# A change to a kernel

A Trainium2 kernel in raw Bass. Each change is traced through the code before it is run; then its result is given, and at the end why.

## The inputs

From the reference program:

~~~python
kernel_name = 'mk_xattn_seq_d4_seqx_r8_bd66a8'
~~~

The reference program's inputs, by name, type and shape:

~~~text
x: float32 [2, 256, 256]
ctx_2048: float32 [2, 512, 256]
mask_BxS2_ik0: int32 [2, 512]
mask_BxS2_bf1: bool [2, 512]
L0_xattn_q_w: float32 [256, 256]
L0_xattn_q_b: float32 [256]
L0_xattn_kv_w: float32 [256, 512]
L0_xattn_kv_b: float32 [512]
L0_xattn_out_w: float32 [256, 256]
L0_xattn_out_b: float32 [256]
L0_xattn_postnorm_w: float32 [256]
L0_xattn_mlp_w1: float32 [256, 1024]
L0_xattn_mlp_b1: float32 [1024]
L0_xattn_mlp_w2: float32 [1024, 256]
L0_xattn_mlp_b2: float32 [256]
L1_xattn_ln1_scale: float32 [256]
L1_xattn_ln1_offset: float32 [256]
L1_xattn_wq1: float32 [256, 2048]
L1_xattn_bq1: float32 [2048]
L1_xattn_wk1: float32 [256, 2048]
L1_xattn_bk1: float32 [2048]
L1_xattn_wv1: float32 [256, 2048]
L1_xattn_bv1: float32 [2048]
L1_xattn_wo1: float32 [2048, 256]
L1_xattn_bo1: float32 [256]
L1_xattn_bias_k1: float32 [1, 1, 16, 128]
L1_xattn_bias_v1: float32 [1, 1, 16, 128]
L1_xattn_ln2_scale: float32 [256]
L1_xattn_ln2_offset: float32 [256]
L1_xattn_wq2: float32 [256, 2048]
L1_xattn_bq2: float32 [2048]
L1_xattn_wk2: float32 [256, 2048]
L1_xattn_bk2: float32 [2048]
L1_xattn_wv2: float32 [256, 2048]
L1_xattn_bv2: float32 [2048]
L1_xattn_wo2: float32 [2048, 256]
L1_xattn_bo2: float32 [256]
L1_xattn_bias_k2: float32 [1, 1, 16, 128]
L1_xattn_bias_v2: float32 [1, 1, 16, 128]
L1_xattn_ln_mlp_scale: float32 [256]
L1_xattn_ln_mlp_offset: float32 [256]
L1_xattn_w_fc1: float32 [256, 1024]
L1_xattn_b_fc1: float32 [1024]
L1_xattn_w_fc2: float32 [1024, 256]
L1_xattn_b_fc2: float32 [256]
L2_xattn_Wq: float32 [256, 256]
L2_xattn_Wk: float32 [256, 256]
L2_xattn_Wv: float32 [256, 256]
L2_xattn_Wo: float32 [256, 256]
L2_xattn_ln_gamma: float32 [256]
L2_xattn_ln_beta: float32 [256]
L2_xattn_gate: float32 [1]
L3_xattn_ln1_w: float32 [256]
L3_xattn_ln1_b: float32 [256]
L3_xattn_q_w: float32 [256, 256]
L3_xattn_q_b: float32 [256]
L3_xattn_k_w: float32 [256, 256]
L3_xattn_k_b: float32 [256]
L3_xattn_v_w: float32 [256, 256]
L3_xattn_v_b: float32 [256]
L3_xattn_cproj_w: float32 [256, 256]
L3_xattn_cproj_b: float32 [256]
L3_xattn_ln2_w: float32 [256]
L3_xattn_ln2_b: float32 [256]
L3_xattn_fc_w: float32 [256, 1024]
L3_xattn_fc_b: float32 [1024]
L3_xattn_proj_w: float32 [1024, 256]
L3_xattn_proj_b: float32 [256]
~~~

## The kernel

This version passes the check below. Parts that the changes do not touch are left out, as marked.

~~~python
from contextlib import ExitStack
import numpy as np
from concourse import mybir
F32 = mybir.dt.float32
F32R = mybir.dt.float32r
I32 = mybir.dt.int32
U8 = mybir.dt.uint8
ALU = mybir.AluOpType
ACT = mybir.ActivationFunctionType
AX = mybir.AxisListType
P = 128
B = 2
Q = 256
S = 512
D = 256
KT = D // P
ROWS = B * Q
RT = ROWS // P
CT = B * S // P
H = 16
DN = D // H
# ... lines 22 to 24 left out
PAIRS = H // 2
MASKED = -float(2 ** 100)
def padded(h):
    return 32 * (h // 4) + h % 4
def raw(ap):
    return ap.bitcast(F32)
class Ring:
    def __init__(self, banks, sem, name):
        self.banks = banks
        self.n = len(banks)
        self.full = sem(f"{name}_full")
# ... lines 36 to 53 left out
def load_table(nc, keep, function):
    nc.scalar.activation(keep["nowhere"][:, :], keep["ident"][:, 0:1], function)
class Chain:
    def __init__(self, engine, done):
        self.engine, self.done, self.count = engine, done, 0
# ... lines 59 to 62 left out
def row_statistics(nc, link, rows, tiles, stats, moments, shifted, eps, centred):
    for t in range(tiles):
        last = nc.vector.bn_stats(stats[:, t, :], rows[:, t, :])
        if t == tiles - 1:
            link(last)
    for t in range(tiles):
        last = nc.vector.bn_aggr(moments[:, t, :], stats[:, t, :])
        if t == tiles - 1:
            link(last)
    if not centred:
        link(nc.vector.tensor_tensor(shifted[:, 0:tiles], moments[:, 0:tiles, 0], moments[:, 0:tiles, 0], ALU.mult))
        link(nc.vector.tensor_tensor(shifted[:, 0:tiles], shifted[:, 0:tiles], moments[:, 0:tiles, 1], ALU.add))
        return nc.vector.tensor_scalar(shifted[:, 0:tiles], shifted[:, 0:tiles], eps, None, ALU.add)
    return nc.vector.tensor_scalar(shifted[:, 0:tiles], moments[:, 0:tiles, 1], eps, None, ALU.add)
class Phase:
# ... lines 78 to 87 left out
    def sb(self, name, shape, dt=F32):
        return self.ctx.enter_context(self.nc.sbuf_tensor(f"{self.name}_{name}", shape, dt))
    def hilo(self, name, shape):
        return self.sb(name + "_hi", shape, F32R), self.sb(name + "_lo", shape, F32R)
    def psum(self, n):
        return [self.ctx.enter_context(self.nc.psum_tensor(f"{self.name}_bank{i}", [P, 512], F32)) for i in range(n)]
# ... lines 94 to 97 left out
        return Ring(banks, self.sem, "ring")
    def block(self):
        return self.ctx.enter_context(self.nc.Block())
def transpose_context(nc, io, keep):
    with Phase(nc, "prep") as ph:
        ctx_rows = ph.sb("ctx_rows", [P, CT, D])
        ring = ph.ring(ph.psum(4))
        loaded, cleared, ident_ready = ph.sem("loaded"), ph.sem("cleared"), ph.sem("ident_ready")
# ... lines 106 to 113 left out
        def _(pool):
            nc.gpsimd.memset(keep["ident"][:, :], 0.0).then_inc(cleared, 1)
            pool.wait_ge(cleared, 1)
            nc.gpsimd.affine_select(out=keep["ident"][:, :], in_=keep["ident"][:, :], compare_op=ALU.not_equal, fill=1.0,
                                    base=0, pattern=[[-1, P]], channel_multiplier=1).then_inc(ident_ready, 1)
        @block.tensor
        def _(pe):
            pe.wait_ge(loaded, 32)
            pe.wait_ge(ident_ready, 1)
            for job, (_, rows, kt, t0) in enumerate(jobs):
                ring.wait_bank(pe, job)
                for t in range(4):
                    last = nc.tensor.transpose(ring.bank(job)[:, t * P:(t + 1) * P],
                                               rows[:, t0 + t, kt * P:(kt + 1) * P], keep["ident"][:, :])
                last.then_inc(ring.full, 1)
        @block.scalar
        def _(act):
            for job, (to, _, kt, t0) in enumerate(jobs):
                act.wait_ge(ring.full, job + 1)
                nc.scalar.copy(to[0][:, kt, t0 * P:t0 * P + 512], ring.bank(job)[:, :]).then_inc(ring.hi_done, 1)
        @block.vector
        def _(dve):
            for job, (to, _, kt, t0) in enumerate(jobs):
                dve.wait_ge(ring.hi_done, job + 1)
                nc.vector.tensor_tensor(to[1][:, kt, t0 * P:t0 * P + 512], ring.bank(job)[:, :],
                                        raw(to[0][:, kt, t0 * P:t0 * P + 512]), ALU.subtract).then_inc(ring.freed_by(job), 1)
def narrow_attention(nc, io, keep, cfg):
    name, nk, queries, sources = cfg["name"], cfg["nk"], cfg["queries"], cfg["keys"]
    nkt = nk // P
    extra = nk - S
    quads = H // 4
    units = B * quads
    OCTETS = B * KT
    with Phase(nc, name) as ph:
# ... lines 148 to 150 left out
        out_bias = ph.sb("out_bias", [P, D])
        gate = ph.sb("gate", [P, 1])
        q_parts = ph.sb("q_parts", [P, 2, KT, ROWS], F32R)
        qT = [q_parts[:, part, :, :] for part in range(2)]
        kT_at = nc.sbuf_base
        assert kT_at % 32 == 0
        kT = ph.hilo("kT", [P, KT, B * nk])
# ... lines 158 to 167 stand in the diff
        stage = flat[:, 0:5 * 512].rearrange("p (i n) -> p i n", i=5)
        if cfg["bias_values"]:
            wide_parts = [nc.alloc_sbuf_tensor_at(f"{name}_wide_wo{i}", [P, heads, D], F32, offset=at)
                          for i, (heads, at) in enumerate(((2 * KT * B * nk // D, kT_at), (2 * KT * ROWS // D, keep["latT_at"])))]
            wide_at = [(i, h) for i, part in enumerate(wide_parts) for h in range(part.shape[1])]
            def wide_wo(at):
                return wide_parts[wide_at[at][0]][:, wide_at[at][1], :]
            wide_cols = ph.sb("wide_cols", [P, 2, 4, H])
            spread = ph.sb("spread", [P, 2, H, 32])
            wide_loaded, cols_loaded, spread_clear, spread_ready = ph.sem("wide_loaded"), ph.sem("cols_loaded"), ph.sem("spread_clear"), ph.sem("spread_ready")
        mask_raw = flat[0:1, 5 * 512:5 * 512 + B * S].bitcast(cfg["mask_dtype"])[:, 0:B * S]
        neg_max, row_sum, inverse = (ph.sb(n, [P, small_slots]) for n in ("neg_max", "row_sum", "inverse"))
        attended = [ph.sb("attended_hi", [P, quads, ROWS], F32R), q_parts[:, :, :, :].rearrange("p s k n -> p (s k) n")]
        mask_row = attended[0][0:1, :, :].rearrange("o k n -> o (k n)")[:, 0:B * nk].rearrange("o (b n) -> o b n", b=B)
        slot_width = -(-nk // 512) * 512
        score_banks = score_slots * slot_width // 512
        banks = ph.psum(8 - score_banks)
        scores = ph.ctx.enter_context(nc.psum_tensor(f"{name}_scores", [P, score_slots, slot_width], F32))
        ring = ph.ring(banks)
        q_dram = nc.dram_tensor(f"{name}_q_dram", [OCTETS, 8, DN, 3, Q], F32).ap()
        k_dram = nc.dram_tensor(f"{name}_k_dram", [OCTETS, 8, DN, 3, nk], F32).ap()
        Q_PARTS, K_PARTS = (0, 1, 0), (0, 0, 1)
        mask_dram = nc.dram_tensor(f"{name}_mask_dram", [1, B, nk], F32).ap()
# ... lines 191 to 194 left out
        zeroed, padding_set, mask_ready, gate_ready = ph.sem("zeroed"), ph.sem("padding_set"), ph.sem("mask_ready"), ph.sem("gate_ready")
        cleared = [ph.sem(f"cleared{i}") for i in range(2)]
        stack_loaded = [ph.sem(f"stack_loaded{i}") for i in range(2)]
        scores_full, max_done, exp_done = ph.sem("scores_full"), ph.sem("max_done"), ph.sem("exp_done")
        inverse_done, normed, dve_done, bias_ready = ph.sem("inverse_done"), ph.sem("normed"), ph.sem("dve_done"), ph.sem("bias_ready")
# ... lines 200 to 204 left out
        key_jobs = {(mt, b): [("k", mt, b, c0, n) for c0, n in ([(0, S)] + ([(S, extra)] if extra else []))]
                    for mt in range(KT) for b in range(B)}
        front = ["rows"] * (KT if cfg["rows"] else 0) + key_jobs[0, 0] + [("q", 0)] + key_jobs[1, 0] + [("q", 1)] + \
                key_jobs[0, 1] + key_jobs[1, 1]
        parts = NormParts(ph, cfg["lnp"]) if cfg["rows"] else None
# ... lines 210 to 212 left out
        tj = 2 * nkt // 4
        HEADS = units * 4
        def key_source(part, kt, b, c0, n):
            src, per = (sources[0], S) if c0 < S else (sources[1], extra)
            at = b * per + (c0 if c0 < S else c0 - S)
            return src[part][:, kt, at:at + n]
        LAG = 3 if nk == S else 2
        def product_before(t):
            return t // 4 - 1 if t % 4 == 1 and t >= 4 else None
        BIAS_UNIT = 2
        order = []
        for t in range(HEADS):
            if product_before(t) is not None:
                order.append(("V", product_before(t), 0))
                if cfg["bias_values"] and product_before(t) == BIAS_UNIT:
# ... lines 228 to 233 stand in the diff
        o0 = u0 + len(order)
        by_act = lambda g, c: c % 2 == 0
        unit_copies = lambda unit: [job_of["T", 4 * unit + j, c] for j in range(4) for c in range(tj)]
        @block.sync
        def _(sp):
            for i in WEIGHTS:
                sp.dma_start(stage[:, i, :], io[cfg["w"]][:, i, :]).then_inc(loaded[i], 16)
# ... lines 241 to 252 left out
            def write(o):
                b, kt = divmod(o, KT)
                ring.wait_evacuated(sp, front.index(key_jobs[kt, b][-1]))
                for c, part in enumerate(K_PARTS):
                    heads = k_dram[o, :, :, c, :].rearrange("h r n -> (h r) n")
                    sp.dma_start(heads, raw(kT[part][:, kt, b * nk:(b + 1) * nk])).then_inc(written[o], 16)
                if o == 0:
                    sp.wait_ge(mask_ready, 1)
                    sp.dma_start(mask_dram, raw(mask_row[:, :, :])).then_inc(mask_written, 16)
                ring.wait_evacuated(sp, front.index(("q", kt)))
                for c, part in enumerate(Q_PARTS):
                    heads = q_dram[o, :, :, c, :].rearrange("h r n -> (h r) n")
                    sp.dma_start(heads, raw(qT[part][:, kt, b * Q:(b + 1) * Q])).then_inc(written[o], 16)
            for o in range(OCTETS):
                b, kt, r = o // KT, o % KT, o % 2
                if o == 0:
                    write(o)
# ... lines 270 to 276 stand in the diff
                    sp.wait_ge(scores_full, 16 * (o - 1))
                for a in range(2):
                    row = 64 * a + 48
                    sp.dma_start(raw(k_stack[r][row:row + 1, :, :]),
                                 mask_dram[0:1, b:b + 1, :].broadcast_to([1, 4, nk])).then_inc(stack_loaded[r], 16)
                sp.wait_ge(written[o], 96)
# ... lines 283 to 289 stand in the diff
                    sp.wait_ge(ring.full, u0)
                    rows = [io[f"L1_wo{i + 1}"].rearrange("(h p) n -> p h n", p=P) for i in range(2)]
                    for part, to in enumerate(wide_parts):
                        n0 = wide_at.index((part, 0))
                        for i in range(2):
                            h0, h1 = max(n0 - i * H, 0), min(n0 + to.shape[1] - i * H, H)
                            if h0 < h1:
                                sp.dma_start(to[:, h0 + i * H - n0:h1 + i * H - n0, :], rows[i][:, h0:h1, :]).then_inc(wide_loaded, 16)
        stack_dmas = 6
        @block.gpsimd
        def _(pool):
            if parts and not parts.plain:
                parts.root(nc, pool)
                pool.wait_ge(parts.rstd_ready, 1)
            if extra:
                nc.gpsimd.memset(raw(mask_row[:, :, S:nk]), 0.0).then_inc(padding_set, 1)
            pool.wait_ge(mask_ready, 1)
            for r in range(2):
                if r:
                    padding = v[:, :, :].rearrange("p t (h d) -> p t h d", d=32)[:, :, :, DN:32]
# ... lines 310 to 320 stand in the diff
            for m in range(2 * HEADS):
                slot, small = m % probs_slots, m % small_slots
                pool.wait_ge(inverse_done, m // 2 + 1)
                nc.gpsimd.tensor_scalar(probs[:, slot, :], probs[:, slot, :], inverse[:, small:small + 1], 1.0,
                                        ALU.mult, ALU.mult).then_inc(normed, 1)
        @block.tensor
        def _(pe):
            for job, item in enumerate(front):
                if item == "rows":
# ... lines 330 to 338 left out
                for kt in range(KT):
                    if kind == "q":
                        out, moving, weight = ring.bank(job)[:, :], [t[:, kt, :] for t in queries], wq
                    else:
                        b, c0, n = item[2:]
                        out, moving, weight = ring.bank(job)[:, 0:n], [key_source(part, kt, b, c0, n) for part in range(2)], wk
                    last = product3(nc, out, [t[:, kt, mt * P:(mt + 1) * P] for t in weight], moving, kt == 0, kt == KT - 1)
                last.then_inc(ring.full, 1)
            for i, (b, t0) in enumerate(v_jobs):
# ... lines 348 to 355 left out
                last.then_inc(ring.full, 1)
            def values_of_bias():
                job = job_of["B", 0, 0]
                pe.wait_ge(spread_ready, 1)
                pe.wait_ge(wide_loaded, 16 * 3)
                ring.wait_bank(pe, job)
                for i in range(2):
                    for c in range(4):
                        for j in range(4):
                            h = 4 * j + c
                            last = nc.tensor.matmul(ring.bank(job)[32 * j:32 * j + 32, i * D:(i + 1) * D], spread[:, i, h, :],
# ... lines 367 to 380 stand in the diff
                ring.wait_bank(pe, job)
                b, quad = divmod(unit, quads)
                for back in range(ring.n):
                    ring.wait_evacuated(pe, unit_copies(unit)[-1 - back])
                for kt in range(nkt):
                    for j in range(4):
                        g = 4 * unit + j
                        moving = probsT[:, g % TSLOTS, :].rearrange("p (t k n) -> p t k n", t=2, k=nkt)[:, :, kt, :]
                        last = nc.tensor.matmul(ring.bank(job)[32 * j:32 * j + 32, 0:Q],
                                                v[:, b * nkt + kt, 32 * (4 * quad + j):32 * (4 * quad + j) + 32],
                                                moving, start=kt == 0, stop=kt == nkt - 1)
                last.then_inc(ring.full, 1)
            for g in range(HEADS + LAG):
                t = g - LAG
                if g < HEADS:
                    octet, e = divmod(g, 8)
# ... lines 397 to 410 stand in the diff
                        if cfg["bias_values"] and product_before(t) == BIAS_UNIT:
                            values_of_bias()
                    transpose_head(t)
            product_v(units - 1)
            pe.wait_ge(w_lo, 5)
            for t in range(RT):
                job, own = o0 + t, quads * (t // 2 + 1) - 1
                if t == 0:
                    ring.wait_evacuated(pe, job_of["V", own, 0])
                if t == 2:
                    ring.wait_evacuated(pe, job_of["V", own - 1, 0])
                ring.wait_bank(pe, job)
                for quad in range(quads):
                    if t == 2 and quad == quads - 1:
                        ring.wait_evacuated(pe, job_of["V", own, 0])
                    last = product3(nc, ring.bank(job)[:, 0:D], [x[:, quad, t * P:(t + 1) * P] for x in attended],
                                    [x[:, quad, :] for x in wo], quad == 0, quad == quads - 1)
                last.then_inc(ring.full, 1)
        def projected(item):
            if item[0] == "q":
                return [t[:, item[1], :] for t in qT], ROWS, item[1]
            kind, mt, b, c0, n = item
            return [t[:, mt, b * nk + c0:b * nk + c0 + n] for t in kT], n, 2 + mt
        @block.scalar
        def _(act):
# ... lines 436 to 444 left out
            for job, item in enumerate(front):
                if item == "rows":
                    continue
                out, n, column = projected(item)
                act.wait_ge(ring.full, job + 1)
# ... lines 450 to 457 left out
            act.wait_ge(padding_set, 2 if extra else 1)
            for i, (b, t0) in enumerate(v_jobs):
                job = v0 + i
                act.wait_ge(ring.full, job + 1)
                for t in range(2):
                    last = nc.scalar.copy(v[:, b * nkt + t0 + t, :].rearrange("p (h d) -> p h d", h=H)[:, :, 0:DN],
                                          ring.bank(job)[:, t * D:(t + 1) * D].rearrange("p (h d) -> p h d", h=H))
                last.then_inc(ring.freed_by(job), 1)
            def evacuate(t):
                if product_before(t) is not None:
                    high_v(product_before(t))
                    if cfg["bias_values"] and product_before(t) == BIAS_UNIT:
                        job = job_of["B", 0, 0]
                        act.wait_ge(ring.full, job + 1)
                        nc.scalar.copy(keep["bias_values"][:, :, :].rearrange("h i n -> h (i n)"),
                                       ring.bank(job)[:, :]).then_inc(ring.freed_by(job), 1)
                for c in range(tj):
                    if by_act(t, c):
                        job = job_of["T", t, c]
                        act.wait_ge(ring.full, job + 1)
                        nc.scalar.copy(probsT[:, t % TSLOTS, c * 512:(c + 1) * 512],
                                       ring.bank(job)[:, :]).then_inc(ring.freed_by(job), 1)
            def high_v(unit):
# ... lines 481 to 483 left out
                b, quad = divmod(unit, quads)
                act.wait_ge(ring.full, job + 1)
                nc.scalar.activation(attended[0][:, quad, b * Q:(b + 1) * Q], ring.bank(job)[:, 0:Q], ACT.Identity,
                                     bias=bias[:, 4 + quad:5 + quad]).then_inc(ring.hi_done, 1)
            for g in range(HEADS + LAG):
                if g < HEADS:
                    for m in (2 * g, 2 * g + 1):
# ... lines 491 to 497 stand in the diff
                if g >= LAG:
                    evacuate(g - LAG)
            high_v(units - 1)
        @block.vector
        def _(dve):
            link = Chain(dve, dve_done)
            if parts:
# ... lines 505 to 508 left out
            for n, i in enumerate(WEIGHTS[:3]):
                dve.wait_ge(w_hi, n + 1)
                nc.vector.scalar_tensor_tensor(w[1][i], stage[:, i, :], 1.0 if i else cfg["scale"], raw(w[0][i]),
                                               ALU.mult, ALU.subtract).then_inc(w_lo, 1)
                if n == 0:
                    dve.wait_ge(bias_loaded, 16)
                    nc.vector.tensor_scalar(bias[:, 0:2], bias[:, 0:2], cfg["scale"], None, ALU.mult).then_inc(bias_ready, 1)
                    dve.wait_ge(mask_loaded, 16)
                    if extra:
                        dve.wait_ge(padding_set, 1)
                    nc.vector.tensor_scalar(mask_row[0:1, :, 0:S], mask_raw[0:1, :].rearrange("o (b s) -> o b s", b=B), 0.0, MASKED,
                                            ALU.is_equal, ALU.mult).then_inc(mask_ready, 1)
# ... lines 521 to 523 left out
            def low(job, nth, out, col, n):
                dve.wait_ge(ring.hi_done, nth + 1)
                nc.vector.scalar_tensor_tensor(out[1], ring.bank(job)[:, 0:n], bias[:, col:col + 1], raw(out[0]),
                                               ALU.add, ALU.subtract).then_inc(ring.freed_by(job), 1)
            for job, item in enumerate(front):
                if item == "rows":
# ... lines 530 to 532 left out
            for n, i in enumerate(WEIGHTS[3:], 3):
                dve.wait_ge(w_hi, n + 1)
                nc.vector.tensor_tensor(w[1][i], stage[:, i, :], raw(w[0][i]), ALU.subtract).then_inc(w_lo, 1)
            if cfg["bias_values"]:
                dve.wait_ge(cols_loaded, 32)
                dve.wait_ge(spread_clear, 1)
                for i in range(2):
                    for c in range(4):
                        last = nc.vector.tensor_tensor(spread[:, i, c:H:4, c], wide_cols[:, i, 3, c:H:4],
                                                       wide_cols[:, i, 2, c:H:4], ALU.subtract)
                last.then_inc(spread_ready, 1)
            def low_v(unit):
# ... lines 545 to 548 left out
                low(job_of["V", unit, 0], v0 + unit, [t[:, quad, b * Q:(b + 1) * Q] for t in attended], 4 + quad, Q)
            for g in range(HEADS + LAG):
                t = g - LAG
                if g < HEADS:
                    for m in (2 * g, 2 * g + 1):
                        small = m % small_slots
                        dve.wait_ge(scores_full, m + 1)
                        nc.vector.tensor_reduce(neg_max[:, small:small + 1], slot_scores(m), AX.X, ALU.max,
                                                negate=True).then_inc(max_done, 1)
                if 1 <= g <= HEADS:
                    dve.wait_ge(exp_done, 2 * g)
                    small = (2 * g - 2) % small_slots
# ... lines 561 to 570 stand in the diff
                        low_v(product_before(t))
                    for c in range(tj):
                        if not by_act(t, c):
                            job = job_of["T", t, c]
                            dve.wait_ge(ring.full, job + 1)
                            nc.vector.tensor_copy(probsT[:, t % TSLOTS, c * 512:(c + 1) * 512],
                                                  ring.bank(job)[:, :]).then_inc(ring.freed_by(job), 1)
# ... lines 578 to 580 left out
            for t in range(RT):
                last = nc.vector.tensor_tensor(keep["x"][:, t, :] if cfg["in_place"] else keep["sum"][:, t, :],
                                               keep["x"][:, t, :], out_bias[:, :], ALU.add)
            link(last)
            low_v(units - 1)
            for t in range(RT):
                job = o0 + t
                rows = (keep["x"] if cfg["in_place"] else keep["sum"])[:, t, :]
                dve.wait_ge(ring.full, job + 1)
                nc.vector.scalar_tensor_tensor(rows, ring.bank(job)[:, 0:D], gate[:, 0:1] if cfg["gated"] else 1.0, rows,
                                               ALU.mult, ALU.add).then_inc(ring.freed_by(job), 1)
class NormParts:
    def __init__(self, ph, lnp, tiles=RT, first=0, tag="", place=None):
        sb = place or ph.sb
# ... lines 595 to 601 left out
        self.normed = sb(tag + "normed", [P, tiles, D])
# ... lines 603 to 620 left out
    def statistics(self, nc, link, rows, eps, centred):
        if self.plain:
            return
        row_statistics(nc, link, rows, self.tiles, self.stats, self.moments, self.shifted, eps,
                       centred).then_inc(self.shifted_ready, 1)
    def apply(self, nc, dve, rows, centred):
# ... lines 627 to 629 left out
        for t in range(self.tiles):
            mean = self.moments[:, t, 0:1] if centred else 0.0
            last = nc.vector.tensor_scalar(self.normed[:, t, :], rows[:, t, :], mean, self.rstd[:, t:t + 1],
                                           ALU.subtract, ALU.mult)
        last.then_inc(self.normed_ready, 1)
    def normalise(self, nc, dve, link, rows, eps, centred):
        self.statistics(nc, link, rows, eps, centred)
        self.apply(nc, dve, rows, centred)
    def transpose(self, nc, pe, ring, keep):
        if not self.plain:
            pe.wait_ge(self.normed_ready, 1)
        rows = keep["x"] if self.plain else self.normed
        for job, (kt, t0) in enumerate(self.jobs, self.first):
            ring.wait_bank(pe, job)
            for t in range(4):
                last = nc.tensor.transpose(ring.bank(job)[:, t * P:(t + 1) * P],
                                           rows[:, t0 + t, kt * P:(kt + 1) * P], keep["ident"][:, :])
            last.then_inc(ring.full, 1)
    def scale(self, nc, act, ring):
        if not self.plain:
            act.wait_ge(self.cols_loaded, 16)
        for job, (kt, t0) in enumerate(self.jobs, self.first):
            act.wait_ge(ring.full, job + 1)
# ... lines 653 to 658 left out
    def split(self, nc, dve, link, ring, out):
        for job, (kt, t0) in enumerate(self.jobs, self.first):
            hi, lo, whole = (t[:, kt, t0 * P:t0 * P + 512] for t in (*out, self.whole))
            dve.wait_ge(ring.hi_done, job + 1)
            link(nc.vector.tensor_copy(hi, whole))
            nc.vector.tensor_tensor(lo, whole, raw(hi), ALU.subtract).then_inc(ring.freed_by(job), 1)
def mlp(nc, io, keep, cfg):
    with Phase(nc, cfg["name"]) as ph:
# ... lines 667 to 678 left out
        ring = ph.ring(ph.psum(4))
# ... lines 680 to 685 left out
        rows = keep[cfg["rows"]]
# ... lines 687 to 718 left out
        def _(pe):
            parts.transpose(nc, pe, ring, keep)
            for m in range(FT):
# ... lines 722 to 730 left out
                last.then_inc(ring.full, 1)
            if cfg["context"]:
                context.transpose(nc, pe, ring, keep)
            if fold:
                ring.wait_bank(pe, fold_job)
                fold.multiply(nc, pe, ring.bank(fold_job)).then_inc(ring.full, 1)
            pe.wait_ge(w_lo, 8)
            for t in range(RT):
                if fold and t == RT - 1:
                    ring.wait_evacuated(pe, fold_job)
                    ring.wait_bank(pe, turn_job)
                    fold.turn(nc, ring.bank(turn_job), keep["ident"][:, :]).then_inc(ring.full, 1)
# ... lines 743 to 749 left out
                last.then_inc(ring.full, 1)
        @block.scalar
        def _(act):
# ... lines 753 to 759 left out
            for m in range(FT):
                job = up0 + m
                act.wait_ge(ring.full, job + 1)
# ... lines 763 to 768 left out
            if fold:
                act.wait_ge(ring.full, fold_job + 1)
                nc.scalar.copy(fold.rows[:, :], ring.bank(fold_job)[:, :]).then_inc(ring.freed_by(fold_job), 1)
                act.wait_ge(ring.full, turn_job + 1)
# ... lines 773 to 776 left out
        def _(dve):
            link = Chain(dve, parts.dve_done)
            parts.normalise(nc, dve, link, rows, cfg["eps"], cfg["centred"])
            for i in range(8):
                dve.wait_ge(w_hi, i + 1)
                nc.vector.tensor_tensor(w[1][:, i, :], stage[:, i, :], raw(w[0][:, i, :]), ALU.subtract).then_inc(w_lo, 1)
                if i == 3:
                    parts.split(nc, dve, link, ring, hT)
            dve.wait_ge(small_loaded, 32)
            for t in range(RT):
                last = nc.vector.tensor_tensor(keep["x"][:, t, :], keep["x"][:, t, :], b2[:, :], ALU.add)
            link(last)
            for m in range(FT):
                job = up0 + m
                dve.wait_ge(ring.hi_done, up0 + m + 1)
                link(nc.vector.tensor_copy(hidden[0][:, m, :], activated[:, m % 4, :]))
                nc.vector.tensor_tensor(hidden[1][:, m, :], activated[:, m % 4, :], raw(hidden[0][:, m, :]),
# ... lines 794 to 804 left out
            for t in range(RT):
                job = down_job(t)
                dve.wait_ge(ring.full, job + 1)
                nc.vector.tensor_tensor(keep["x"][:, t, :], ring.bank(job)[:, 0:D], keep["x"][:, t, :],
                                        ALU.add).then_inc(ring.freed_by(job), 1)
class BiasKeyFold:
    def __init__(self, ph):
        self.wq = [ph.sb(f"fold_wq{i}", [P, H, D]) for i in range(2)]
        self.cols = [ph.sb(f"fold_cols{i}", [P, 4, H]) for i in range(2)]
        self.spread = ph.sb("fold_spread", [P, 2, H, 32])
        self.rows = ph.sb("fold_rows", [P, 2 * D])
# ... lines 816 to 823 left out
    def spread_keys(self, nc, dve):
        dve.wait_ge(self.cols_loaded, 32)
        dve.wait_ge(self.clear, 1)
        for i in range(2):
            for c in range(4):
                last = nc.vector.tensor_copy(self.spread[:, i, c:H:4, c], self.cols[i][:, 1, c:H:4])
# ... lines 830 to 840 left out
    def turn(self, nc, bank, ident):
        for x in range(2 * KT):
            last = nc.tensor.transpose(bank[:, x * P:(x + 1) * P], self.rows[:, x * P:(x + 1) * P], ident)
        return last
def wide_attentions(nc, io, keep):
# ... lines 846 to 850 left out
    SK = S // P
# ... lines 852 to 861 left out
    with Phase(nc, name) as ph:
# ... lines 863 to 866 left out
        k = [ph.hilo(f"k{j}", [P, 2, B * S]) for j in range(2)]
        v = [ph.hilo(f"v{j}", [P, CT, 2 * DW]) for j in range(2)]
        cols = [ph.sb(f"cols{i}", [P, 4, H]) for i in range(LAYERS)]
        bk = [ph.sb(f"bk{i}", [P, H]) for i in range(LAYERS)]
        out_bias = [ph.sb(f"out_bias{i}", [P, D]) for i in range(LAYERS)]
        bias_product = [ph.sb(f"bias_product{i}", [P, H]) for i in range(LAYERS)]
        probs = ph.sb("probs", [P, 2, 2, S])
        probsT = [ph.hilo(f"probsT{j}", [P, 2 * SK * P]) for j in range(2)]
        attended = [ph.hilo(f"attended{j}", [P, Q]) for j in range(2)]
        top, neg_max, bias_shifted = ph.sb("top", [P, 2]), ph.sb("neg_max", [P, 2, 2]), ph.sb("bias_shifted", [P, 2, 2])
# ... lines 877 to 887 left out
        job_of, n = {}, 0
# ... lines 889 to 920 left out
        sums = ph.ctx.enter_context(nc.psum_tensor(f"{name}_sums", [P, RT, D], F32))
        ring = ph.ring(banks)
        loaded, small_loaded = [ph.sem(f"loaded{j}") for j in range(2)], ph.sem("small_loaded")
        pool_done, w_ready, wo_ready = ph.sem("pool_done"), ph.sem("w_ready"), ph.sem("wo_ready")
        cols_scaled, out_done, scores_full = ph.sem("cols_scaled"), ph.sem("out_done"), ph.sem("scores_full")
        max_done, exp_done, normed, dve_done = ph.sem("max_done"), ph.sem("exp_done"), ph.sem("normed"), ph.sem("dve_done")
# ... lines 927 to 952 left out
        def _(pool):
            link = Chain(pool, pool_done)
# ... lines 955 to 957 left out
            for p in range(ALL):
                j = p % 2
                if p:
                    pool.wait_ge(loaded[j], 16 * (p // 2 + p % 2))
                    link(nc.gpsimd.tensor_scalar(stage[j][:, 0:512], stage[j][:, 0:512], scale, 1.0, ALU.mult, ALU.mult))
                    if p >= 2:
                        pool.wait_ge(ring.full, last_projection(p - 2) + 1)
# ... lines 965 to 975 left out
                nc.gpsimd.tensor_tensor(wo[j][1][:, :, :].rearrange("p h n -> p (h n)"), part,
                                        raw(wo[j][0][:, :, :]).rearrange("p h n -> p (h n)"), ALU.subtract).then_inc(wo_ready, 1)
        @block.tensor
        def _(pe):
            def project(p, item):
# ... lines 981 to 997 left out
                last.then_inc(ring.full, 1)
            def score(g):
                j, hh, b, h = unit(g)
                if g:
                    pe.wait_ge(exp_done, 3 * g - 1)
# ... lines 1003 to 1006 left out
                last.then_inc(scores_full, 1)
            def transposes(g):
                for qt in range(2):
                    job = job_of["T", g, qt]
                    pe.wait_ge(normed, 2 * g + qt + 1)
# ... lines 1012 to 1015 left out
                    last.then_inc(ring.full, 1)
            def product_v(g):
                j, hh, b, h = unit(g)
                job = job_of["V", g]
                ring.wait_evacuated(pe, job_of["T", g, 0])
                ring.wait_evacuated(pe, job_of["T", g, 1])
# ... lines 1022 to 1026 left out
                last.then_inc(ring.full, 1)
# ... lines 1028 to 1037 left out
            def bias_probabilities(layer):
# ... lines 1039 to 1041 left out
                    last = nc.tensor.transpose(ring.bank(job)[:, t * P:(t + 1) * P], bias_probs[:, t, :], keep["ident"][:, :])
                last.then_inc(ring.full, 1)
# ... lines 1044 to 1049 left out
            def queries(layer):
# ... lines 1051 to 1066 left out
                last.then_inc(ring.full, 1)
# ... lines 1068 to 1115 left out
        def _(act):
            load_table(nc, keep, ACT.Exp)
            def high(job, out, column, n=512):
                act.wait_ge(ring.full, job + 1)
# ... lines 1120 to 1130 left out
            for layer in range(LAYERS):
# ... lines 1132 to 1140 left out
                act.wait_ge(ring.full, job + 1)
                nc.scalar.mul(keep["bias_scores"][:, :, :].rearrange("p t h -> p (t h)"), ring.bank(job)[:, 0:RT * H],
                              scale).then_inc(ring.hi_done, 1)
                for gl in range(GL + 1):
# ... lines 1145 to 1149 left out
                    if gl < GL:
                        act.wait_ge(max_done, g + 1)
                        for qt in range(2):
                            nc.scalar.activation(probs[:, g % 2, qt, :], scores[:, qt, :], ACT.Exp, bias=neg_max[:, g % 2, qt:qt + 1],
                                                 accum_out=row_sum[:, g % 2, qt:qt + 1]).then_inc(exp_done, 1)
                        nc.scalar.activation(bias_prob[:, g % 2, :], bias_shifted[:, g % 2, :], ACT.Exp).then_inc(exp_done, 1)
                        for item in share(p + 1, u):
                            high(job_of[p + 1, item], destination(p + 1, item)[0], bias_of(p + 1, item))
                    else:
                        job = job_of["bias", layer]
                        act.wait_ge(ring.full, job + 1)
# ... lines 1161 to 1165 left out
        def _(dve):
            link = Chain(dve, dve_done)
            highs = [0]
            def low(job, out, column, n=512):
# ... lines 1170 to 1172 left out
                if column is None:
                    nc.vector.tensor_tensor(out[1], source, raw(out[0]), ALU.subtract).then_inc(ring.freed_by(job), 1)
# ... lines 1175 to 1177 left out
            def low_weights(n, c):
                dve.wait_ge(first_hi, n)
                part = np.s_[:, c * 512:(c + 1) * 512]
                nc.vector.scalar_tensor_tensor(w[0][1][part], stage[0][part], 1.0 if c else scale, raw(w[0][0][part]),
                                               ALU.mult, ALU.subtract).then_inc(first_lo, 1)
            def split_norm(layer):
                norm = parts[layer]
                for job, (kt, t0) in enumerate(norm.jobs, norm.first):
# ... lines 1186 to 1189 left out
                    nc.vector.tensor_tensor(lo, whole, raw(hi), ALU.subtract).then_inc(ring.freed_by(job), 1)
            for layer in range(LAYERS):
# ... lines 1192 to 1199 left out
                if layer == 0:
# ... lines 1201 to 1203 left out
                    for i in range(LAYERS):
                        link(nc.vector.tensor_tensor(bias_product[i][:, :], cols[i][:, 0, :], cols[i][:, 1, :], ALU.mult))
                        nc.vector.tensor_scalar(cols[i][:, 0, :], cols[i][:, 0, :], scale, None, ALU.mult).then_inc(cols_scaled, 1)
# ... lines 1207 to 1225 left out
                for gl in range(GL + 1):
# ... lines 1227 to 1229 left out
                    if gl < GL:
                        j, hh, b, h = unit(g)
                        dve.wait_ge(scores_full, g + 1)
# ... lines 1233 to 1235 left out
                        nc.vector.tensor_tensor(bias_shifted[:, s, :], keep["bias_scores"][:, 2 * b:2 * b + 2, h], neg_max[:, s, :],
                                                ALU.add).then_inc(max_done, 1)
# ... lines 1238 to 1240 left out
                    if gl < GL:
                        dve.wait_ge(exp_done, 3 * (g + 1))
# ... lines 1243 to 1245 left out
                        for qt in range(2):
                            nc.vector.tensor_scalar(probs[:, s, qt, :], probs[:, s, qt, :], inverse[:, qt:qt + 1], None,
                                                    ALU.mult).then_inc(normed, 1)
# ... lines 1249 to 1256 left out
def program(nc, io):
    with ExitStack() as ctx:
        def sb(name, shape, dt=F32):
            return ctx.enter_context(nc.sbuf_tensor(name, shape, dt))
        keep = {"x": sb("x_rows", [P, RT, D]), "sum": sb("sum_rows", [P, RT, D]), "ident": sb("ident", [P, P]), "nowhere": sb("nowhere", [P, 1]),
                "bias_scores": sb("bias_scores", [P, RT, H]), "neg_bias_scores": sb("neg_bias_scores", [P, RT, H]),
                "bias_values": sb("bias_values", [P, 2, D]), "folded": sb("folded", [P, 2, KT, H])}
# ... lines 1264 to 1272 left out
        mlp(nc, io, keep, dict(name="L0m", rows="sum", lnp="L0_lnp", eps=1e-6, centred=False, w="L0_wm", b1="L0_b1", b2="L0_b2",
                               gelu=ACT.Gelu_apprx_tanh, out=None, fold=True, context=None))
# ... lines 1275 to 1285 left out
        mlp(nc, io, keep, dict(name="L3m", rows="x", lnp="L3_ln2p", eps=1e-5, centred=True, w="L3_wm", b1="L3_b1", b2="L3_b2",
                               gelu=ACT.Gelu_apprx_tanh, out="out", fold=False, context=None))
def kernel(**inputs):
# ... lines 1289 to 1339 left out
    for name, value in t.items():
        arrays[f"in_{name}"] = np.ascontiguousarray(value)
        io[name] = nc.dram_tensor(f"in_{name}", value.shape, mybir.dt.from_np(value.dtype), kind="ExternalInput").ap()
    io["out"] = nc.dram_tensor("out_x", (B, Q, D), F32, kind="ExternalOutput").ap()
# ... lines 1344 to 1346 left out
~~~

## The check

Each version is built for the chip and then run in the instruction-level simulator with its race detector on. The run must end, and the outputs must be finite and agree with the reference within bounds. A version can fail by a data race, a semaphore race, a deadlock, NaN or inf, wrong values, a read of memory that it has not written, or a refusal by the build. The simulator fills memory that was never written with NaN and refuses most reads of bytes that still belong to an earlier tile.

## Change 1, to the kernel above

~~~diff
--- before.py
+++ after.py
@@ -158,10 +158,11 @@
         v = ph.sb("v", [P, B * nkt, H * 32])
         k_stack = [ph.sb("k_stack", [P, 4, nk], F32R),
                    w_qkv[:, :, :, :].rearrange("p s i n -> p (s i n)")[:, 0:4 * nk].rearrange("p (t n) -> p t n", t=4)]
-        q_stack = [ph.sb(f"q_stack{i}", [P, 2, 4, Q], F32R) for i in range(2)]
-        score_slots, probs_slots, small_slots = (4, 8, 8) if nk == S else (2, 6, 8)
+        beside = nk == S
+        q_stack = [ph.sb(f"q_stack{i}", [P, 1 if beside else 2, 4, Q], F32R) for i in range(2)]
+        score_slots, probs_slots, small_slots = (4, 12, 12) if beside else (2, 6, 8)
         probs = ph.sb("probs", [P, probs_slots, nk])
-        spoiled = ph.sb("spoiled", [P, 2])
+        spoiled = ph.sb("spoiled", [P, 2, 2])
         TSLOTS = 5
         probsT = ph.sb("probsT", [P, TSLOTS, 2 * nkt * P])
         flat = probsT[:, :, :].rearrange("p s n -> p (s n)")
@@ -228,6 +229,9 @@
                     order.append(("B", 0, 0))
             order += [("T", t, c) for c in range(tj)]
         order.append(("V", units - 1, 0))
+        def made(m):
+            return (m // 4 * 2 + m % 2, m // 2 % 2) if beside else (m // 2, m % 2)
+        nth = {made(m): m for m in range(2 * HEADS)}
         def slot_scores(m):
             return scores[:, m % score_slots, 0:nk]
         job_of = {what: u0 + i for i, what in enumerate(order)}
@@ -270,7 +274,7 @@
                 if o == 1:
                     for other in range(1, OCTETS):
                         write(other)
-                sp.wait_ge(cleared[r], 3)
+                sp.wait_ge(cleared[r], 2 if beside else 3)
                 if o == 0:
                     sp.wait_ge(mask_written, 16)
                 if o >= 2:
@@ -283,7 +287,7 @@
                 for a in range(2):
                     rows = slice(64 * a, 64 * a + 48)
                     sp.dma_start(raw(k_stack[r][rows, :, :]), k_dram[o, a:8:2, :, :, :].rearrange("t r c n -> (r c) t n")).then_inc(stack_loaded[r], 16)
-                    sp.dma_start(raw(q_stack[r][rows, a, :, :]), q_dram[o, a:8:2, :, :, :].rearrange("t r c n -> (r c) t n")).then_inc(stack_loaded[r], 16)
+                    sp.dma_start(raw(q_stack[r][rows, 0 if beside else a, :, :]), q_dram[o, a:8:2, :, :, :].rearrange("t r c n -> (r c) t n")).then_inc(stack_loaded[r], 16)
                 if o == 1 and cfg["bias_values"]:
                     for other in range(2, OCTETS):
                         sp.wait_ge(written[other], 96)
@@ -310,11 +314,14 @@
                     nc.gpsimd.memset(padding, 0.0).then_inc(padding_set, 1)
                     if cfg["bias_values"]:
                         nc.gpsimd.memset(spread[:, :, :, :], 0.0).then_inc(spread_clear, 1)
-                nc.gpsimd.memset(raw(q_stack[r][:, :, :, :]), 0.0).then_inc(zeroed, 1)
-                pool.wait_ge(zeroed, r + 1)
-                for a in range(2):
-                    nc.gpsimd.memset(raw(q_stack[r][64 * a + 32:64 * a + 64, a, :, :]), 1.0).then_inc(cleared[r], 1)
-                pool.wait_ge(cleared[r], 2)
+                if beside:
+                    nc.gpsimd.memset(raw(q_stack[r][:, :, :, :]), 1.0).then_inc(cleared[r], 1)
+                else:
+                    nc.gpsimd.memset(raw(q_stack[r][:, :, :, :]), 0.0).then_inc(zeroed, 1)
+                    pool.wait_ge(zeroed, r + 1)
+                    for a in range(2):
+                        nc.gpsimd.memset(raw(q_stack[r][64 * a + 32:64 * a + 64, a, :, :]), 1.0).then_inc(cleared[r], 1)
+                    pool.wait_ge(cleared[r], 2)
                 if r:
                     pool.wait_ge(ring.full, u0)
                 nc.gpsimd.memset(raw(k_stack[r][:, :, :]), 0.0).then_inc(cleared[r], 1)
@@ -367,14 +374,14 @@
                                                     wide_wo(i * H + h), start=c == 0, stop=c == 3)
                 last.then_inc(ring.full, 1)
             def transpose_head(g):
-                pe.wait_ge(normed, 2 * g + 2)
+                pe.wait_ge(normed, max(nth[g, 0], nth[g, 1]) + 1)
                 for c in range(tj):
                     job = job_of["T", g, c]
                     ring.wait_bank(pe, job)
                     for i in range(4):
                         qt, kt = divmod(4 * c + i, nkt)
                         last = nc.tensor.transpose(ring.bank(job)[:, i * P:(i + 1) * P],
-                                                   probs[:, (2 * g + qt) % probs_slots, kt * P:(kt + 1) * P], keep["ident"][:, :])
+                                                   probs[:, nth[g, qt] % probs_slots, kt * P:(kt + 1) * P], keep["ident"][:, :])
                     last.then_inc(ring.full, 1)
             def product_v(unit):
                 job = job_of["V", unit, 0]
@@ -397,14 +404,22 @@
                     r = octet % 2
                     if e == 0:
                         pe.wait_ge(stack_loaded[r], 16 * stack_dmas * (octet // 2 + 1))
-                    for qt in range(2):
-                        m = 2 * g + qt
-                        if m >= score_slots:
-                            pe.wait_ge(exp_done, m - score_slots + 1)
-                        for c0, n in [(0, S)] + ([(S, extra)] if extra else []):
-                            last = nc.tensor.matmul(slot_scores(m)[:, c0:c0 + n], q_stack[r][:, e % 2, e // 2, qt * P:(qt + 1) * P],
-                                                    k_stack[r][:, e // 2, c0:c0 + n], start=True, stop=True)
-                        last.then_inc(scores_full, 1)
+                    if beside:
+                        if 2 * g + 1 >= score_slots:
+                            pe.wait_ge(exp_done, 2 * g + 2 - score_slots)
+                        for a in range(2):
+                            half, qt = np.s_[64 * a:64 * a + 64], g % 2
+                            nc.tensor.matmul(slot_scores(2 * g + a), q_stack[r][half, 0, e // 2, qt * P:(qt + 1) * P],
+                                             k_stack[r][half, e // 2, :], start=True, stop=True).then_inc(scores_full, 1)
+                    else:
+                        for qt in range(2):
+                            m = 2 * g + qt
+                            if m >= score_slots:
+                                pe.wait_ge(exp_done, m - score_slots + 1)
+                            for c0, n in ((0, S), (S, extra)):
+                                last = nc.tensor.matmul(slot_scores(m)[:, c0:c0 + n], q_stack[r][:, e % 2, e // 2, qt * P:(qt + 1) * P],
+                                                        k_stack[r][:, e // 2, c0:c0 + n], start=True, stop=True)
+                            last.then_inc(scores_full, 1)
                 if t >= 0:
                     if product_before(t) is not None:
                         product_v(product_before(t))
@@ -491,7 +506,7 @@
                         small = m % small_slots
                         act.wait_ge(max_done, m + 1)
                         if m >= probs_slots:
-                            act.wait_ge(ring.full, job_of["T", (m - probs_slots) // 2, tj - 1] + 1)
+                            act.wait_ge(ring.full, job_of["T", made(m - probs_slots)[0], tj - 1] + 1)
                         nc.scalar.activation(probs[:, m % probs_slots, :], slot_scores(m), ACT.Exp,
                                              bias=neg_max[:, small:small + 1],
                                              accum_out=row_sum[:, small:small + 1]).then_inc(exp_done, 1)
@@ -561,10 +576,11 @@
                     if 2 * g - 2 >= small_slots:
                         dve.wait_ge(normed, 2 * g - small_slots)
                     sums = row_sum[:, small:small + 2]
-                    if cfg["nan_if_masked"] and (g - 1) % H == 0:
-                        link(nc.vector.tensor_scalar(spoiled[:, :], neg_max[:, small:small + 2], -MASKED, 0.0, ALU.mult, ALU.mult))
-                        link(nc.vector.tensor_tensor(spoiled[:, :], spoiled[:, :], sums, ALU.add))
-                        sums = spoiled[:, :]
+                    if cfg["nan_if_masked"] and (g - 1) % H < (2 if beside else 1):
+                        own = spoiled[:, (g - 1) % 2, :]
+                        link(nc.vector.tensor_scalar(own, neg_max[:, small:small + 2], -MASKED, 0.0, ALU.mult, ALU.mult))
+                        link(nc.vector.tensor_tensor(own, own, sums, ALU.add))
+                        sums = own
                     nc.vector.reciprocal(inverse[:, small:small + 2], sums).then_inc(inverse_done, 1)
                 if t >= 0:
                     if product_before(t) is not None:
~~~

### Trace

1. The hunks, in order.
 - Allocation: `beside = nk == S`; each `q_stack` loses one of its two middle slices when beside; `probs_slots, small_slots` go from 8 to 12; `spoiled` becomes `[P, 2, 2]`.
 - `made`/`nth`: a map between score index m and (head, query tile).
 - SP: the `cleared[r]` threshold becomes 2 when beside; the q DMA goes to slice 0.
 - Pool: one memset of 1.0 replaces zero, wait, two memsets of ones, wait.
 - PE transposes: `normed` threshold and slot go through `nth`.
 - PE scores: two 64-row matmuls into two slots per g.
 - ACT: the probs reuse wait goes through `made`.
 - DVE: the poisoning of sums covers two pairs, in separate slices.

2. Space, for nk = 512. Each `q_stack` falls from 2·4·256·4 = 8192 to 4096 bytes, so 8192 are freed. `probs` grows by 4·512·4 = 8192. The three small tensors grow by 16 bytes each and `spoiled` by 8, so the net is +56 bytes before rounding. The full total cannot be formed, as other allocations are left out. `kT_at` is taken before these, so its assert and the `wide_parts` addresses do not move. A small residual risk stays.

3. Index map. `made(0..3)` gives (0,0), (1,0), (0,1), (1,1); `made(4)` is (2,0); `made(63)` is (31,1). With HEADS = 32 the map covers all 64 pairs once. PE at g = 0 issues m = 0, 1 with qt = 0 for a = 0, 1, heads 0 and 1; at g = 1, m = 2, 3 with qt = 1. Both g share e//2 = 0. At g = 13, e = 5, e//2 = 2, qt = 1, m = 26, 27; `made(26)` = (12,1) and `made(27)` = (13,1), which in octet 1 are heads 4 and 5, and `a:8:2` puts head 4 at t = 2 of a = 0 and head 5 at t = 2 of a = 1. They agree. When not beside, `made` is (m//2, m%2), the former order.

4. Do the 64 rows hold what is needed? q rows 64a..64a+47 come from `q_dram`, rows 64a+48..64a+63 are 1.0. k rows 64a..64a+47 come from `k_dram`, row 64a+48 is the mask, 49..63 are zero. The product is 48 terms plus one mask. The zero slice of the earlier layout served to cancel the other half in a 128-row contraction; with the half excluded it has no task. All 64 rows are written before any read, so no NaN enters.

5. Is the matmul legal? Stationary `[64, 128]` and moving `[64, 512]` start at partition 0 or 64, both allowed tile rows; the types are F32R as before. The output is 512 fp32, one bank. The Trainium skill's PSUM page warns that different row tiles must not write one bank × quadrant together. Slots 2g and 2g+1 are adjacent banks modulo 4: g = 0 uses banks 0, 1, g = 1 uses 2, 3, g = 2 uses 0, 1 again. Even banks only ever take a = 0 and odd banks a = 1, and reuse is behind an `exp_done` wait. `start=True` clears bits only in its own bank. No clash.

6. Score reuse. At g = 2 the wait is `exp_done` ≥ 2, covering m = 0 and 1, the old holders of slots 0 and 1. At g = 31 it is 60, covering m = 59 and below, and m = 62, 63 replace 58, 59. DVE's maximum precedes the exp through `max_done`, so both readers are finished.

7. Clearing. SP waits `cleared[r]` ≥ 2; Pool posts one for the q memset and one for the k memset, so 2 needs both. The two memsets touch different tensors, so the removed inner waits guarded nothing here: the zero-then-ones overlap is gone. `zeroed` is unused when beside, with no remaining waiter. For r = 1 the `ring.full` wait still stands before the memset on the `w_qkv` alias.

8. Reloads. Six DMAs per octet remain, so `16 * stack_dmas` fits. At o = 2 SP waits `scores_full` ≥ 16; octet 0 makes exactly 16 increments, now one per matmul. The skill's TensorE page says MATMULs complete in program order even across row groups, so 16 means every read of stack 0 is over. For o = 3 the figure is 32. Each reload leaves the ones and zeros intact.

9. `probs` reuse. ACT at m = 12 waits for the last T job of `made(0)` = head 0; m = 13 for head 1; m = 14 for head 0; m = 15 for head 1. Head 1 is transposed by PE at g = 4, with LAG 3, while m = 13 belongs to g = 6. Could that lock? Bank turnover up to head 1 needs only ACT's copies of the `v_jobs` banks, made before its loop over g, so before ACT's g = 6. For m = 60, `made(48)` is head 24, transposed at g = 27 against ACT's g = 30. No cycle, and the full increment follows the transposes of both query tiles.

10. `normed` thresholds. Head 0 needs max(0, 2)+1 = 3; head 1 needs 4; head 30 needs 63; head 31 needs 64. m = 2 has its inverse at DVE g = 2, which needs scores up to m = 5, issued by PE at g = 2, before head 0 transposes at g = 3. In general head 2k waits on DVE iteration 2k+2, fed by PE iteration 2k+2, ahead of PE's transposes at 2k+3. At the end Pool reaches 64 from DVE's g = 32, and head 31 is transposed at g = 34.

11. Small slots. At DVE g = 7 slots 0, 1 of `inverse` are rewritten under `normed` ≥ 2, the two old readers. `neg_max` for m = 12 follows `scores_full` 13, itself behind `exp_done` ≥ 10 at PE g = 6, so exp 0 has read it. `row_sum` for m = 12 waits on `max_done` 13, posted after the reciprocal of g = 1 on the same in-order queue. Pairs never straddle 12, since 2g−2 is even.

12. Poisoning. `(g - 1) % 16 < 2` takes pairs (0,1) and (2,3): heads 0 and 1 at both query tiles, a superset of head 0. For ordinary rows the term is x·2^100·0 = 0, so sums are unchanged. `own` is `[P, 2]`, like `sums`, and each dependent step has `link`; slices of g = 1 and g = 2 are apart. A fully masked row still spoils its sum.

13. Weighing: no ordering, count or shape fails. The riskiest new access is the 64-row matmul pair into neighbouring banks, closed by `slot_scores(2 * g + a)` with four one-bank slots and the `exp_done` wait. What is left open is the net 56 bytes of space and unseen lines. The forecast is that this version should pass.

Verdict before the run: it passes the check (chance of passing: 85 in 100).

### Result

The version passed the check. It also gave the right result on a Trainium2 chip.

## Why change 1 passed

A near version failed with a data race:

~~~text
RaceCondition: Serialization hazard (Pool instruction with Q7 core 2 writing SBUF partitions 32-47 then Pool instruction with Q7 core 0 writing SBUF partitions 32-47): the earlier instruction is Pool instruction #177 and engine Pool is only synchronized with Pool instructions through #175 when the current instruction issues; two Q7 cores both reading, or both writing, the same 16 SBUF partitions at the same time can corrupt data and hang the Pool engine (seen on trn2 hardware). Make the Pool engine wait for the earlier instruction's completion before it issues the current one.
Earlier instruction:
[cut]
~~~

From that version to this one (the hunks that bear on the fault; 2 others are left out):

~~~diff
--- before.py
+++ after.py
@@ -275,5 +275,5 @@
                     for other in range(1, OCTETS):
                         write(other)
-                sp.wait_ge(cleared[r], 3)
+                sp.wait_ge(cleared[r], 2 if beside else 3)
                 if o == 0:
                     sp.wait_ge(mask_written, 16)
@@ -315,10 +315,12 @@
                     if cfg["bias_values"]:
                         nc.gpsimd.memset(spread[:, :, :, :], 0.0).then_inc(spread_clear, 1)
-                if not beside:
+                if beside:
+                    nc.gpsimd.memset(raw(q_stack[r][:, :, :, :]), 1.0).then_inc(cleared[r], 1)
+                else:
                     nc.gpsimd.memset(raw(q_stack[r][:, :, :, :]), 0.0).then_inc(zeroed, 1)
                     pool.wait_ge(zeroed, r + 1)
-                for a in range(2):
-                    nc.gpsimd.memset(raw(q_stack[r][64 * a + 32:64 * a + 64, 0 if beside else a, :, :]), 1.0).then_inc(cleared[r], 1)
-                pool.wait_ge(cleared[r], 2)
+                    for a in range(2):
+                        nc.gpsimd.memset(raw(q_stack[r][64 * a + 32:64 * a + 64, a, :, :]), 1.0).then_inc(cleared[r], 1)
+                    pool.wait_ge(cleared[r], 2)
                 if r:
                     pool.wait_ge(ring.full, u0)
~~~

The clearing of `q_stack` on Pool is where this could most easily have broken. In the near version the beside path issued two memsets on `64 * a + 32:64 * a + 64`, starting at partitions 32 and 96. By the settled count from the operand's start partition, core 0 writes 32-47 in the first of them. The message names an earlier Pool instruction in which core 2 wrote 32-47, which fits an operand starting at partition 0, and a later one in which core 0 wrote the same range. Likely the earlier one is a full-height memset just before, such as the padding one for r = 1; the message does not print it.

In the passing version the beside path has one memset, `raw(q_stack[r][:, :, :, :]), 1.0`, over all partitions. It starts at partition 0, like its printed full-height neighbours, so each core keeps its own 16 partitions and no wait is needed. Where offset memsets remain, in the `else` branch, `pool.wait_ge(zeroed, r + 1)` stands before them and `pool.wait_ge(cleared[r], 2)` after them. The rule comes from the message. SP's threshold of 2 then matches one q and one k increment.

The trace in hindsight. The forecast was right, but step 7 closed the Pool clearing for an incomplete reason. It says the removed waits "guarded nothing here" because "The two memsets touch different tensors". The rule is by SBUF partitions across Q7 cores, not by tensor; what makes the waits needless is that the new memset starts at partition 0, as its neighbours do. Step 13 names the 64-row matmul pair as the riskiest access and passes over Pool.

The counts hold on recount: the net 56 bytes, `cleared` at 2, 16 `scores_full` increments per octet, `normed` 3, 4, 63, 64, and `made(48)` as head 24. The run settles the doubt over space and, for the simulator, the unseen lines; the chip gave the right result too.

To carry over. When Pool memsets are merged or their waits removed, compare the start partition of each Pool operand with its neighbours' on that queue: where the partition ranges overlap, different starts can put different Q7 cores on the same 16 partitions, and where both read, or both write, them, a completion wait or an explicit drain is needed even between different tensors.
